# A change to a kernel

A Trainium2 kernel in Tile for eight cores. Each change is traced through the code before it is run; then its result is given, and at the end why.

## The inputs

From the reference program:

~~~python
kernel_name = 'mk_xattn_seq_d1_seqx_r4_086c36'
~~~

The reference program's inputs, by name, type and shape, before any split over the cores:

~~~text
x: bfloat16 [8, 256, 256]
ctx_1024: bfloat16 [8, 77, 256]
L0_xattn_wq: bfloat16 [256, 256]
L0_xattn_bq: bfloat16 [256]
L0_xattn_wk: bfloat16 [256, 256]
L0_xattn_bk: bfloat16 [256]
L0_xattn_wv: bfloat16 [256, 256]
L0_xattn_bv: bfloat16 [256]
L0_xattn_wo: bfloat16 [256, 256]
L0_xattn_bo: bfloat16 [256]
L0_xattn_ln1_g: bfloat16 [256]
L0_xattn_ln1_b: bfloat16 [256]
L0_xattn_ln2_g: bfloat16 [256]
L0_xattn_ln2_b: bfloat16 [256]
L0_xattn_w1: bfloat16 [256, 1024]
L0_xattn_b1: bfloat16 [1024]
L0_xattn_w2: bfloat16 [1024, 256]
L0_xattn_b2: bfloat16 [256]
~~~

## The kernel

This version passes the check below.

~~~python
import concourse.bass as bass
import concourse.tile as tile
from concourse import mybir
from concourse.kernels.custom_comms.operand import get_peer_info
from concourse.libnrt import ArmIdentity
from concourse.masks import make_identity
BF = mybir.dt.bfloat16
F32 = mybir.dt.float32
I32 = mybir.dt.int32
ALU = mybir.AluOpType
ACTF = mybir.ActivationFunctionType
AX = mybir.AxisListType
POOL = mybir.EngineType.Pool
NODE = 128
SK = 77
HD = 16
E = 256
EPS = 1e-5
P = 128
def input_shard_spec():
    batch = ("core_a", "core_b", "hbm")
    return {"x": (batch, None, None), "ctx_1024": (batch, None, None)}
def kernel(tc: tile.TileContext, ins: dict, outs: list) -> None:
    nc = tc.nc
    out = outs[0]
    w = {k.replace("L0_xattn_", ""): v for k, v in ins.items()}
    with (
        tc.sbuf_pool(name="sb", bufs=1) as sb,
        tc.psum_pool(name="ps", bufs=1) as ps,
    ):
        recv = [sb.tile([P, 8, E], BF, name=f"recv{h}") for h in range(2)]
        yo = [sb.tile([P, E], BF, name=f"yo{h}") for h in range(2)]
        x = sb.tile([P, 2, E], BF, name="x")
        ctx = sb.tile([P, E], BF, name="ctx")
        wq = sb.tile([P, 2, E], BF, name="wq")
        wk = sb.tile([P, 2, E], BF, name="wk")
        wv = sb.tile([P, 2, E], BF, name="wv")
        wo = sb.tile([P, 2, E], BF, name="wo")
        w1 = sb.tile([P, 2, 4 * E], BF, name="w1")
        w2 = sb.tile([P, 8, E], BF, name="w2")
        col = {k: sb.tile([P, 2], BF, name=f"c_{k}") for k in ("ln1_g", "ln1_b", "bq", "bk", "ln2_g", "ln2_b")}
        b1r = sb.tile([P, 4 * E], BF, name="b1r")
        ones = sb.tile([P, P], BF, name="ones")
        bc = {k: sb.tile([P, E], BF, name=f"r_{k}") for k in ("bv", "bo", "b2")}
        def wview(a):
            return a[:, :].rearrange("(k p) n -> p k n", p=P)
        def cview(a):
            return a[:].rearrange("(m p) -> p m", p=P)
        def load_row(eng, k):
            eng.dma_start(out=bc[k][:], in_=w[k][:].unsqueeze(0).to_broadcast([P, E]))
        nc.gpsimd.memset(b1r[:], 0.0)
        nc.sync.dma_start(out=x[:], in_=w["x"][0].rearrange("(t p) e -> p t e", p=P))
        nc.scalar.dma_start(out=ctx[:SK], in_=w["ctx_1024"][0])
        nc.gpsimd.dma_start(out=col["ln1_g"][:], in_=cview(w["ln1_g"]))
        nc.sync.dma_start(out=wk[:], in_=wview(w["wk"]))
        nc.scalar.dma_start(out=wq[:], in_=wview(w["wq"]))
        nc.gpsimd.dma_start(out=col["ln1_b"][:], in_=cview(w["ln1_b"]))
        nc.sync.dma_start(out=wv[:], in_=wview(w["wv"]))
        nc.sync.dma_start(out=col["bk"][:], in_=cview(w["bk"]))
        nc.scalar.dma_start(out=col["bq"][:], in_=cview(w["bq"]))
        load_row(nc.sync, "bv")
        nc.sync.dma_start(out=wo[:], in_=wview(w["wo"]))
        load_row(nc.sync, "bo")
        nc.sync.dma_start(out=w1[:], in_=wview(w["w1"]))
        nc.sync.dma_start(out=w2[:], in_=wview(w["w2"]))
        nc.sync.dma_start(out=b1r[0:1, :], in_=w["b1"][:].unsqueeze(0))
        nc.sync.dma_start(out=col["ln2_g"][:], in_=cview(w["ln2_g"]))
        nc.sync.dma_start(out=col["ln2_b"][:], in_=cview(w["ln2_b"]))
        load_row(nc.sync, "b2")
        ident = sb.tile([P, P], BF, name="ident")
        make_identity(nc, ident[:])
        nc.gpsimd.memset(ones[:], 1.0)
        iot = sb.tile([P, 1], I32, name="iot")
        bit = sb.tile([P, 1], I32, name="bit")
        mask = sb.tile([P, 2], F32, name="mask")
        nc.gpsimd.iota(iot[:], pattern=[[0, 1]], base=0, channel_multiplier=1)
        nc.vector.tensor_scalar(bit[:], iot[:], 4, 1, ALU.logical_shift_right, ALU.bitwise_and)
        nc.vector.tensor_copy(mask[:, 1:2], bit[:])
        nc.vector.tensor_scalar(mask[:, 0:1], mask[:, 1:2], -1.0, 1.0, ALU.mult, ALU.add)
        nhalf = sb.tile([P, 3], F32, name="nhalf")
        nc.vector.memset(nhalf[:], -0.5)
        mneg = [sb.tile([P, 4, 32], BF, name=f"mneg{h}") for h in range(2)]
        for h in range(2):
            nc.vector.memset(mneg[h][:], 0.0)
        va = sb.tile([P, 16, HD + 1], BF, name="va")
        nc.gpsimd.memset(va[:, :, HD:], 1.0)
        for h in range(2):
            nc.gpsimd.memset(recv[h][:], 0.0)
        collective = tc.collective(
            replica_groups=[list(range(8))], shared_outs=[recv[0][:], recv[1][:]], sems=2
        )
        cc = collective.__enter__()
        st = sb.tile([P, 3, nc.vector.BN_STATS_DIM], F32, name="st")
        mv = sb.tile([P, 3, 2], F32, name="mv")
        ve = sb.tile([P, 3], F32, name="ve")
        rstd = sb.tile([P, 3], F32, name="rstd")
        nc.vector.memset(mv[:], 1.0)
        rows = [ctx[:SK], x[:, 0, :], x[:, 1, :]]
        npart = [SK, P, P]
        for i in range(3):
            n = npart[i]
            nc.vector.bn_stats(st[:n, i, :], rows[i])
            nc.vector.bn_aggr(mv[:n, i, :], st[:n, i, :])
        nc.vector.tensor_scalar(ve[:], mv[:, :, 1], EPS, None, ALU.add)
        nc.gpsimd.tensor_tensor(rstd[:], ve[:], nhalf[:], ALU.pow)
        ch = sb.tile([P, E], BF, name="ch")
        xh = sb.tile([P, 2, E], BF, name="xh")
        hats = [ch[:SK], xh[:, 0, :], xh[:, 1, :]]
        for i in range(3):
            n = npart[i]
            nc.vector.tensor_scalar(
                hats[i], rows[i], mv[:n, i, 0:1], rstd[:n, i : i + 1], ALU.subtract, ALU.mult
            )
        ctp = ps.tile([P, 2, P], BF, name="ctp", tag="t", bufs=4)
        cT = sb.tile([P, 2, SK], BF, name="cT")
        for k in range(2):
            nc.tensor.transpose(ctp[:, k, :SK], ch[:SK, k * P : (k + 1) * P], ident[:SK, :SK])
        for k in range(2):
            nc.vector.tensor_scalar(
                cT[:, k, :], ctp[:, k, :SK], col["ln1_g"][:, k : k + 1], col["ln1_b"][:, k : k + 1], ALU.mult, ALU.add
            )
        xtp = ps.tile([P, 2, E], BF, name="xtp", tag="t", bufs=4)
        xT = sb.tile([P, 2, E], BF, name="xT")
        for k in range(2):
            for t in range(2):
                nc.tensor.transpose(
                    xtp[:, k, t * P : (t + 1) * P], xh[:, t, k * P : (k + 1) * P], ident[:]
                )
            nc.vector.tensor_scalar(
                xT[:, k, :], xtp[:, k, :], col["ln1_g"][:, k : k + 1], col["ln1_b"][:, k : k + 1], ALU.mult, ALU.add
            )
        kps = ps.tile([P, 2, SK], F32, name="kps", tag="t", bufs=4)
        kq = sb.tile([P, 2, 2, SK], BF, name="kq")
        for m in range(2):
            for k in range(2):
                nc.tensor.matmul(
                    kps[:, m, :], wk[:, k, m * P : (m + 1) * P], cT[:, k, :], start=k == 0, stop=k == 1
                )
            nc.vector.scalar_tensor_tensor(
                kq[:, m, :, :],
                kps[:, m, :].unsqueeze(1).to_broadcast([P, 2, SK]),
                col["bk"][:, m : m + 1],
                mask[:, :].unsqueeze(2).to_broadcast([P, 2, SK]),
                ALU.add,
                ALU.mult,
            )
        qps = ps.tile([P, 2, E], F32, name="qps", tag="t", bufs=4)
        qT = sb.tile([P, 2, E], BF, name="qT")
        for m in range(2):
            for k in range(2):
                nc.tensor.matmul(
                    qps[:, m, :], wq[:, k, m * P : (m + 1) * P], xT[:, k, :], start=k == 0, stop=k == 1
                )
            nc.scalar.activation(qT[:, m, :], qps[:, m, :], ACTF.Identity, bias=col["bq"][:, m : m + 1])
        vps = ps.tile([P, E], F32, name="vps", tag="s", bufs=3)
        for k in range(2):
            nc.tensor.matmul(vps[:SK], cT[:, k, :], wv[:, k, :], start=k == 0, stop=k == 1)
        xbo = sb.tile([P, 2, E], F32, name="xbo")
        for t in range(2):
            nc.gpsimd.tensor_tensor(xbo[:, t, :], x[:, t, :], bc["bo"][:], ALU.add)
        pT = [sb.tile([P, 4, 4, P], BF, name=f"pT{h}") for h in range(2)]
        mT = [sb.tile([P, P], BF, name=f"mT{h}") for h in range(2)]
        for h in range(2):
            q = slice(h * P, (h + 1) * P)
            for j in range(4):
                r = slice(32 * j, 32 * j + 32)
                s = ps.tile([P, 4, SK], F32, name="s", tag="s", bufs=3)
                for m in range(2):
                    nc.tensor.matmul(
                        s[:, 2 * m : 2 * m + 2, :],
                        qT[r, m, q],
                        kq[r, m, :, :],
                        start=True,
                        stop=True,
                        tile_position=(32 * j, 0),
                    )
                nc.vector.tensor_reduce(mneg[h][:, j, 0:4], s[:], AX.X, ALU.max, negate=True)
            mtp = ps.tile([P, P], BF, name="mtp", tag="m", bufs=1)
            nc.tensor.transpose(mtp[:], mneg[h][:].rearrange("p a b -> p (a b)"), ident[:])
            nc.vector.tensor_copy(mT[h][:], mtp[:])
            for j in range(4):
                r = slice(32 * j, 32 * j + 32)
                sT = ps.tile([P, 4, P], F32, name="sT", tag="t", bufs=4)
                for i in range(4):
                    nc.tensor.matmul(
                        sT[:SK, i, :],
                        kq[r, i // 2, i % 2, :],
                        qT[r, i // 2, q],
                        start=i == 0,
                        stop=False,
                        skip_group_check=True,
                        tile_position=(32 * j, 0),
                    )
                for i in range(4):
                    nc.tensor.matmul(
                        sT[:SK, i, :],
                        ident[r, 32 * j + i : 32 * j + i + 1].to_broadcast([32, SK]),
                        mT[h][r, :],
                        start=False,
                        stop=i == 3,
                        skip_group_check=True,
                        tile_position=(32 * j, 0),
                    )
                nc.scalar.activation(pT[h][:SK, j, :, :], sT[:SK], ACTF.Exp, scale=0.25)
            if h == 0:
                nc.vector.tensor_tensor(
                    va[:SK, :, :HD],
                    vps[:SK].rearrange("p (a b) -> p a b", a=16),
                    bc["bv"][:SK].rearrange("p (a b) -> p a b", a=16),
                    ALU.add,
                )
        x2 = [sb.tile([P, E], F32, name=f"x2_{h}") for h in range(2)]
        x2b = [sb.tile([P, E], F32, name=f"x2b_{h}") for h in range(2)]
        yT = [sb.tile([P, 2, P], BF, name=f"yT{h}") for h in range(2)]
        nc.scalar.preload_act_table(ACTF.Gelu)
        for h in range(2):
            ops = ps.tile([P, 16, HD + 1], F32, name="ops", tag="s", bufs=3)
            for j in range(4):
                for i in range(4):
                    hd = 8 * (i // 2) + 2 * j + i % 2
                    nc.tensor.matmul(ops[:, hd, :], pT[h][:SK, j, i, :], va[:SK, hd, :], start=True, stop=True)
            rs = sb.tile([P, 16], F32, name=f"rs{h}")
            on = sb.tile([P, 16, HD], BF, name=f"on{h}")
            nc.vector.reciprocal(rs[:], ops[:, :, HD])
            nc.vector.tensor_tensor(
                on[:], ops[:, :, :HD], rs[:].unsqueeze(2).to_broadcast([P, 16, HD]), ALU.mult
            )
            otp = ps.tile([P, 2, P], BF, name="otp", tag="m", bufs=1)
            oT = sb.tile([P, 2, P], BF, name=f"oT{h}")
            onf = on[:].rearrange("p a b -> p (a b)")
            for k in range(2):
                nc.tensor.transpose(otp[:, k, :], onf[:, k * P : (k + 1) * P], ident[:])
            nc.vector.tensor_copy(oT[:], otp[:])
            aps = ps.tile([P, E], F32, name="aps", tag="s", bufs=3)
            for k in range(2):
                nc.tensor.matmul(aps[:], oT[:, k, :], wo[:, k, :], start=k == 0, stop=k == 1)
            nc.vector.tensor_tensor(x2[h][:], aps[:], xbo[:, h, :], ALU.add)
            st2 = sb.tile([P, nc.vector.BN_STATS_DIM], F32, name=f"st2{h}")
            mv2 = sb.tile([P, 2], F32, name=f"mv2{h}")
            ve2 = sb.tile([P, 1], F32, name=f"ve2{h}")
            rs2 = sb.tile([P, 1], F32, name=f"rs2{h}")
            yh = sb.tile([P, E], BF, name=f"yh{h}")
            nc.vector.bn_stats(st2[:], x2[h][:])
            nc.vector.bn_aggr(mv2[:], st2[:])
            nc.vector.tensor_scalar(ve2[:], mv2[:, 1:2], EPS, None, ALU.add)
            nc.gpsimd.tensor_tensor(rs2[:], ve2[:], nhalf[:, 0:1], ALU.pow)
            nc.vector.tensor_scalar(yh[:], x2[h][:], mv2[:, 0:1], rs2[:], ALU.subtract, ALU.mult)
            nc.gpsimd.tensor_tensor(x2b[h][:], x2[h][:], bc["b2"][:], ALU.add)
            ytp = ps.tile([P, 2, P], BF, name="ytp", tag="m", bufs=1)
            for k in range(2):
                nc.tensor.transpose(ytp[:, k, :], yh[:, k * P : (k + 1) * P], ident[:])
                nc.vector.tensor_scalar(
                    yT[h][:, k, :], ytp[:, k, :], col["ln2_g"][:, k : k + 1], col["ln2_b"][:, k : k + 1], ALU.mult, ALU.add
                )
        for h in range(2):
            hT = sb.tile([P, 8, P], BF, name=f"hT{h}")
            for g in range(2):
                hp = ps.tile([P, 4, P], F32, name="hp", tag="t", bufs=4)
                for mm in range(4):
                    m = 4 * g + mm
                    nc.tensor.matmul(
                        hp[:, mm, :], b1r[:, m * P : (m + 1) * P], ones[:],
                        start=mm == 0, stop=False, skip_group_check=True,
                    )
                for mm in range(4):
                    m = 4 * g + mm
                    for k in range(2):
                        nc.tensor.matmul(
                            hp[:, mm, :], w1[:, k, m * P : (m + 1) * P], yT[h][:, k, :],
                            start=False, stop=mm == 3 and k == 1, skip_group_check=True,
                        )
                nc.scalar.activation(hT[:, 4 * g : 4 * g + 4, :], hp[:], ACTF.Gelu)
            yps = ps.tile([P, E], F32, name="yps", tag="s", bufs=3)
            for m in range(8):
                nc.tensor.matmul(yps[:], hT[:, m, :], w2[:, m, :], start=m == 0, stop=m == 7)
            nc.vector.tensor_tensor(yo[h][:], yps[:], x2b[h][:], ALU.add)
        for arm in tc.SwitchCoreId([POOL], n=NODE):
            r = arm.logical % 8
            if r == 0:
                cc.wait_entry_barrier(synchronizes=[recv[0][:], recv[1][:]])
                total = 0
                for src in range(1, 8):
                    peer = _arm_of(arm.logical + src)
                    total += bin(get_peer_info(peer.pa, arm.pa).peer_dma_mask).count("1")
                for h in range(2):
                    cc.wait_inc(cc.sems[h], total, acquire=[recv[h][:]])
            else:
                to = _arm_of(arm.logical - r)
                info = get_peer_info(arm.pa, to.pa)
                for h in range(2):
                    cc.remote_dma(
                        recv[h][:, r, :],
                        yo[h][:],
                        remote_sem=cc.sems[h],
                        pid=info.peer_pid,
                        routing_id=info.peer_routing_id,
                        dma_engine_mask=info.peer_dma_mask,
                    )
        collective.__exit__(None, None, None)
        for h in range(2):
            q = slice(h * P, (h + 1) * P)
            nc.sync.dma_start(out=out[0, q, :], in_=yo[h][:])
            nc.sync.dma_start(out=out[1:8, q, :].rearrange("b p e -> p b e"), in_=recv[h][:, 1:8, :])
def _arm_of(logical):
    for k in range(NODE):
        a = ArmIdentity(k, n=NODE)
        if a.logical == logical:
            return a
    raise AssertionError(logical)
~~~

## The check

Each version is built for the chip and then run in the instruction-level simulator with its race detector on. The run must end, and the outputs must be finite and agree with the reference within bounds. A version can fail by a data race, a semaphore race, a deadlock, NaN or inf, wrong values, a read of memory that it has not written, or a refusal by the build. The simulator fills memory that was never written with NaN and refuses most reads of bytes that still belong to an earlier tile. Tile gives a tile its slot at its first write; tiles of one tag take their slots in the order in which the code first writes them, while other ready work may be reordered; a deadlock over slots is found when the kernel is built.

## Change 1, to the kernel above

~~~diff
--- before.py
+++ after.py
@@ -6,17 +6,21 @@
 from concourse.masks import make_identity
 BF = mybir.dt.bfloat16
 F32 = mybir.dt.float32
-I32 = mybir.dt.int32
 ALU = mybir.AluOpType
 ACTF = mybir.ActivationFunctionType
 AX = mybir.AxisListType
+ET = mybir.EngineType
 POOL = mybir.EngineType.Pool
 NODE = 128
 SK = 77
+KA = 64
+KB = SK - KA
+RB = 8 * KB
 HD = 16
 E = 256
 EPS = 1e-5
 P = 128
+WARM = 16
 def input_shard_spec():
     batch = ("core_a", "core_b", "hbm")
     return {"x": (batch, None, None), "ctx_1024": (batch, None, None)}
@@ -24,256 +28,389 @@
     nc = tc.nc
     out = outs[0]
     w = {k.replace("L0_xattn_", ""): v for k, v in ins.items()}
+    V, A, G, T, S = nc.vector, nc.scalar, nc.gpsimd, nc.tensor, nc.sync
     with (
         tc.sbuf_pool(name="sb", bufs=1) as sb,
         tc.psum_pool(name="ps", bufs=1) as ps,
     ):
         recv = [sb.tile([P, 8, E], BF, name=f"recv{h}") for h in range(2)]
-        yo = [sb.tile([P, E], BF, name=f"yo{h}") for h in range(2)]
-        x = sb.tile([P, 2, E], BF, name="x")
+        x = [sb.tile([P, E], BF, name=f"x{h}") for h in range(2)]
         ctx = sb.tile([P, E], BF, name="ctx")
         wq = sb.tile([P, 2, E], BF, name="wq")
         wk = sb.tile([P, 2, E], BF, name="wk")
         wv = sb.tile([P, 2, E], BF, name="wv")
         wo = sb.tile([P, 2, E], BF, name="wo")
         w1 = sb.tile([P, 2, 4 * E], BF, name="w1")
+        w1g = sb.tile([P, 2, 4 * E], BF, name="w1g")
         w2 = sb.tile([P, 8, E], BF, name="w2")
-        col = {k: sb.tile([P, 2], BF, name=f"c_{k}") for k in ("ln1_g", "ln1_b", "bq", "bk", "ln2_g", "ln2_b")}
+        col = {
+            k: sb.tile([P, 2], BF, name=f"c_{k}") for k in ("ln1_g", "ln1_b", "bq", "bk", "bv", "ln2_g", "ln2_b")
+        }
         b1r = sb.tile([P, 4 * E], BF, name="b1r")
+        bor = sb.tile([P, 2, E], BF, name="bor")
         ones = sb.tile([P, P], BF, name="ones")
-        bc = {k: sb.tile([P, E], BF, name=f"r_{k}") for k in ("bv", "bo", "b2")}
+        ident = sb.tile([P, P], BF, name="ident")
+        eps = sb.tile([P, 1], F32, name="eps")
+        dmy = sb.tile([P, E], BF, name="dmy")
+        mask8 = sb.tile([P, 8], BF, name="mask8")
+        maskB = sb.tile([P, 8], F32, name="maskB")
+        maskK = sb.tile([P, 8, 80], BF, name="maskK")
+        vA = sb.tile([P, 16, HD + 1], BF, name="vA")
+        vB = sb.tile([P, 16, HD + 1], BF, name="vB")
         def wview(a):
             return a[:, :].rearrange("(k p) n -> p k n", p=P)
         def cview(a):
             return a[:].rearrange("(m p) -> p m", p=P)
-        def load_row(eng, k):
-            eng.dma_start(out=bc[k][:], in_=w[k][:].unsqueeze(0).to_broadcast([P, E]))
-        nc.gpsimd.memset(b1r[:], 0.0)
-        nc.sync.dma_start(out=x[:], in_=w["x"][0].rearrange("(t p) e -> p t e", p=P))
-        nc.scalar.dma_start(out=ctx[:SK], in_=w["ctx_1024"][0])
-        nc.gpsimd.dma_start(out=col["ln1_g"][:], in_=cview(w["ln1_g"]))
-        nc.sync.dma_start(out=wk[:], in_=wview(w["wk"]))
-        nc.scalar.dma_start(out=wq[:], in_=wview(w["wq"]))
-        nc.gpsimd.dma_start(out=col["ln1_b"][:], in_=cview(w["ln1_b"]))
-        nc.sync.dma_start(out=wv[:], in_=wview(w["wv"]))
-        nc.sync.dma_start(out=col["bk"][:], in_=cview(w["bk"]))
-        nc.scalar.dma_start(out=col["bq"][:], in_=cview(w["bq"]))
-        load_row(nc.sync, "bv")
-        nc.sync.dma_start(out=wo[:], in_=wview(w["wo"]))
-        load_row(nc.sync, "bo")
-        nc.sync.dma_start(out=w1[:], in_=wview(w["w1"]))
-        nc.sync.dma_start(out=w2[:], in_=wview(w["w2"]))
-        nc.sync.dma_start(out=b1r[0:1, :], in_=w["b1"][:].unsqueeze(0))
-        nc.sync.dma_start(out=col["ln2_g"][:], in_=cview(w["ln2_g"]))
-        nc.sync.dma_start(out=col["ln2_b"][:], in_=cview(w["ln2_b"]))
-        load_row(nc.sync, "b2")
-        ident = sb.tile([P, P], BF, name="ident")
-        make_identity(nc, ident[:])
-        nc.gpsimd.memset(ones[:], 1.0)
-        iot = sb.tile([P, 1], I32, name="iot")
-        bit = sb.tile([P, 1], I32, name="bit")
-        mask = sb.tile([P, 2], F32, name="mask")
-        nc.gpsimd.iota(iot[:], pattern=[[0, 1]], base=0, channel_multiplier=1)
-        nc.vector.tensor_scalar(bit[:], iot[:], 4, 1, ALU.logical_shift_right, ALU.bitwise_and)
-        nc.vector.tensor_copy(mask[:, 1:2], bit[:])
-        nc.vector.tensor_scalar(mask[:, 0:1], mask[:, 1:2], -1.0, 1.0, ALU.mult, ALU.add)
-        nhalf = sb.tile([P, 3], F32, name="nhalf")
-        nc.vector.memset(nhalf[:], -0.5)
-        mneg = [sb.tile([P, 4, 32], BF, name=f"mneg{h}") for h in range(2)]
-        for h in range(2):
-            nc.vector.memset(mneg[h][:], 0.0)
-        va = sb.tile([P, 16, HD + 1], BF, name="va")
-        nc.gpsimd.memset(va[:, :, HD:], 1.0)
-        for h in range(2):
-            nc.gpsimd.memset(recv[h][:], 0.0)
+        def loadc(eng, k):
+            eng.dma_start(out=col[k][:], in_=cview(w[k]))
         collective = tc.collective(
             replica_groups=[list(range(8))], shared_outs=[recv[0][:], recv[1][:]], sems=2
         )
+        region = tc.manual_schedule(engines={ET.PE, ET.DVE, ET.Activation, ET.Pool, ET.SP})
+        region.__enter__()
+        S.dma_start(out=ctx[:SK], in_=w["ctx_1024"][0])
+        S.dma_start(out=x[0][:], in_=w["x"][0, 0:P, :])
+        S.dma_start(out=wk[:], in_=wview(w["wk"]))
+        S.dma_start(out=wq[:], in_=wview(w["wq"]))
+        S.dma_start(out=x[1][:], in_=w["x"][0, P : 2 * P, :])
+        A.preload_act_table_set("natural_log_exp_and_others")
+        loadc(A, "bk")
+        loadc(A, "bq")
+        loadc(G, "ln1_g")
+        loadc(G, "ln1_b")
+        V.memset(dmy[:], 0.0)
+        V.memset(eps[:], EPS)
+        V.memset(ones[:], 1.0)
+        V.memset(mask8[:], 1.0)
+        V.memset(maskB[:], 1.0)
+        V.memset(vA[:], 0.0)
+        V.memset(vA[0:KA, 0:16:2, HD:], 1.0)
+        V.memset(vA[KA:P, 1:16:2, HD:], 1.0)
+        V.memset(b1r[:], 0.0)
+        V.memset(bor[:], 0.0)
+        make_identity(nc, ident[:])
+        def band(t, n):
+            G.affine_select(
+                out=t[:], in_=t[:], compare_op=ALU.is_ge, fill=0.0, base=0, pattern=[[-n, 8]], channel_multiplier=1
+            )
+            G.affine_select(
+                out=t[:], in_=t[:], compare_op=ALU.is_ge, fill=0.0, base=n - 1, pattern=[[n, 8]], channel_multiplier=-1
+            )
+        band(mask8, HD)
+        band(maskB, KB)
+        V.tensor_copy(maskK[:], mask8[:].unsqueeze(2).to_broadcast([P, 8, 80]))
+        V.memset(recv[0][:, 1:8, :], 0.0)
+        V.memset(recv[1][:, 1:8, :], 0.0)
+        S.dma_start(out=wv[:], in_=wview(w["wv"]))
+        S.dma_start(out=w1[:], in_=wview(w["w1"]))
+        loadc(S, "ln2_g")
+        S.dma_start(out=wo[:], in_=wview(w["wo"]))
+        S.dma_start(out=bor[0:1, 0, :], in_=w["bo"][:].unsqueeze(0))
+        loadc(S, "bv")
+        loadc(S, "ln2_b")
+        S.dma_start(out=b1r[0:1, :], in_=w["b1"][:].unsqueeze(0))
+        S.dma_start(out=w2[:], in_=wview(w["w2"]))
+        S.dma_start(out=bor[0:1, 1, :], in_=w["b2"][:].unsqueeze(0))
         cc = collective.__enter__()
+        dps = ps.tile([P, E], F32, name="dps", tag="a1", bufs=1)
+        for _ in range(WARM):
+            T.matmul(dps[:], dmy[:, :P], dmy[:], start=True, stop=True)
         st = sb.tile([P, 3, nc.vector.BN_STATS_DIM], F32, name="st")
         mv = sb.tile([P, 3, 2], F32, name="mv")
-        ve = sb.tile([P, 3], F32, name="ve")
+        lv = sb.tile([P, 3], F32, name="lv")
         rstd = sb.tile([P, 3], F32, name="rstd")
-        nc.vector.memset(mv[:], 1.0)
-        rows = [ctx[:SK], x[:, 0, :], x[:, 1, :]]
+        rows = [ctx[:SK], x[0][:], x[1][:]]
+        hat = [sb.tile([P, E], BF, name=f"hat{i}") for i in range(3)]
         npart = [SK, P, P]
-        for i in range(3):
+        tT = [sb.tile([P, 2, npart[i]], BF, name=f"tT{i}") for i in range(3)]
+        def stats(i):
             n = npart[i]
-            nc.vector.bn_stats(st[:n, i, :], rows[i])
-            nc.vector.bn_aggr(mv[:n, i, :], st[:n, i, :])
-        nc.vector.tensor_scalar(ve[:], mv[:, :, 1], EPS, None, ALU.add)
-        nc.gpsimd.tensor_tensor(rstd[:], ve[:], nhalf[:], ALU.pow)
-        ch = sb.tile([P, E], BF, name="ch")
-        xh = sb.tile([P, 2, E], BF, name="xh")
-        hats = [ch[:SK], xh[:, 0, :], xh[:, 1, :]]
-        for i in range(3):
+            V.bn_stats(st[:n, i, :], rows[i])
+            V.bn_aggr(mv[:n, i, :], st[:n, i, :])
+            A.activation(lv[:n, i : i + 1], mv[:n, i, 1:2], ACTF.Ln, bias=eps[:n])
+            A.activation(rstd[:n, i : i + 1], lv[:n, i : i + 1], ACTF.Exp, scale=-0.5)
+        def norm(i):
             n = npart[i]
-            nc.vector.tensor_scalar(
-                hats[i], rows[i], mv[:n, i, 0:1], rstd[:n, i : i + 1], ALU.subtract, ALU.mult
-            )
-        ctp = ps.tile([P, 2, P], BF, name="ctp", tag="t", bufs=4)
-        cT = sb.tile([P, 2, SK], BF, name="cT")
+            V.tensor_scalar(
+                hat[i][:n], rows[i], mv[:n, i, 0:1], rstd[:n, i : i + 1], ALU.subtract, ALU.mult
+            )
+        gf = sb.tile([P, 2], F32, name="gf")
+        def flip(i, tag, bufs):
+            n = npart[i]
+            tp = ps.tile([P, 2, P], BF, name=f"tp{i}", tag=tag, bufs=bufs)
+            for k in range(2):
+                T.transpose(tp[:, k, :n], hat[i][:n, k * P : (k + 1) * P], ident[:n, :n])
+            V.tensor_scalar(
+                tT[i][:, 0, :], tp[:, 0, :n], col["ln1_g"][:, 0:1], col["ln1_b"][:, 0:1], ALU.mult, ALU.add
+            )
+            A.activation(
+                tT[i][:, 1, :], tp[:, 1, :n], ACTF.Identity, scale=gf[:, 1:2], bias=col["ln1_b"][:, 1:2]
+            )
+        qT = [sb.tile([P, 2, P], BF, name=f"qT{h}") for h in range(2)]
+        def project_q(h, tag, bufs):
+            qps = ps.tile([P, 2, P], F32, name=f"qps{h}", tag=tag, bufs=bufs)
+            for m in range(2):
+                for k in range(2):
+                    T.matmul(
+                        qps[:, m, :], wq[:, k, m * P : (m + 1) * P], tT[1 + h][:, k, :], start=k == 0, stop=k == 1
+                    )
+            V.tensor_scalar(qT[h][:, 0, :], qps[:, 0, :], col["bq"][:, 0:1], None, ALU.add)
+            A.activation(qT[h][:, 1, :], qps[:, 1, :], ACTF.Identity, bias=col["bq"][:, 1:2])
+        stats(0)
+        stats(1)
+        norm(0)
+        norm(1)
+        V.tensor_copy(gf[:], col["ln1_g"][:])
+        flip(0, "s", 2)
+        flip(1, "t", 3)
+        kps = ps.tile([P, 2, SK], F32, name="kps", tag="s", bufs=2)
+        kT = sb.tile([P, 2, SK], BF, name="kT")
+        kblk = [sb.tile([P, 8, 80], BF, name=f"kblk{m}") for m in range(2)]
+        for m in range(2):
+            for k in range(2):
+                T.matmul(kps[:, m, :], wk[:, k, m * P : (m + 1) * P], tT[0][:, k, :], start=k == 0, stop=k == 1)
+            A.activation(kT[:, m, :], kps[:, m, :], ACTF.Identity, bias=col["bk"][:, m : m + 1])
+        def spread(m, half):
+            hh = slice(4 * half, 4 * half + 4)
+            V.tensor_tensor(
+                kblk[m][:, hh, :SK],
+                kT[:, m, :].unsqueeze(1).to_broadcast([P, 4, SK]),
+                maskK[:, hh, :SK],
+                ALU.mult,
+            )
+        spread(0, 0)
+        project_q(0, "t", 3)
+        spread(0, 1)
+        mneg = [[sb.tile([P, 8], BF, name=f"mneg{h}{m}") for m in range(2)] for h in range(2)]
+        pA = [sb.tile([P, 2, 4, P], BF, name=f"pA{h}") for h in range(2)]
+        pB = [sb.tile([P, 2, P], BF, name=f"pB{h}") for h in range(2)]
+        sTm = {}
+        sTb = {}
+        def smax(h, m, half):
+            hh = slice(4 * half, 4 * half + 4)
+            s = ps.tile([P, 4, SK], F32, name="s", tag="s", bufs=2)
+            T.matmul(s[:], qT[h][:, m, :], kblk[m][:, hh, :SK], start=True, stop=True)
+            V.tensor_reduce(mneg[h][m][:, hh], s[:], AX.X, ALU.max, negate=True)
+        def scores(h, m):
+            sT = ps.tile([P, 4, P], F32, name="sT", tag="t", bufs=3)
+            sTm[h, m] = sT
+            for t in range(4):
+                T.matmul(
+                    sT[:, t, :], kblk[m][:, 2 * t : 2 * t + 2, :KA], qT[h][:, m, :],
+                    start=t == 0, stop=False, skip_group_check=True,
+                )
+        def scores_b(h, m):
+            if m == 0:
+                sTb[h] = ps.tile([P, 2, P], F32, name="sTb", tag="t", bufs=3)
+            T.matmul(
+                sTb[h][:RB, m, :], kblk[m][:, :, KA:SK], qT[h][:, m, :],
+                start=m == 0, stop=False, skip_group_check=True,
+            )
+        def shift(h, m, half):
+            for t in (2 * half, 2 * half + 1):
+                T.matmul(
+                    sTm[h, m][:, t, :],
+                    mneg[h][m][:, 2 * t : 2 * t + 2].unsqueeze(2).to_broadcast([P, 2, KA]),
+                    ident[:], start=False, stop=t == 3, skip_group_check=True,
+                )
+        def shift_b(h, m):
+            T.matmul(
+                sTb[h][:RB, m, :], mneg[h][m][:].unsqueeze(2).to_broadcast([P, 8, KB]),
+                ident[:], start=False, stop=m == 1, skip_group_check=True,
+            )
+        def expo(h, m):
+            A.activation(pA[h][:, m, :, :], sTm[h, m][:], ACTF.Exp, scale=0.25)
+        def expo_b(h):
+            A.activation(pB[h][:RB], sTb[h][:RB], ACTF.Exp, scale=0.25)
+        smax(0, 0, 0)
+        smax(0, 0, 1)
+        spread(1, 0)
+        spread(1, 1)
+        stats(2)
+        norm(2)
+        scores(0, 0)
+        smax(0, 1, 0)
+        smax(0, 1, 1)
+        shift(0, 0, 0)
+        shift(0, 0, 1)
+        expo(0, 0)
+        flip(2, "m", 1)
+        scores(0, 1)
+        project_q(1, "m", 1)
+        scores_b(0, 0)
+        scores_b(0, 1)
+        shift(0, 1, 0)
+        shift(0, 1, 1)
+        expo(0, 1)
+        shift_b(0, 0)
+        shift_b(0, 1)
+        expo_b(0)
+        vps = ps.tile([P, 2, E], F32, name="vps", tag="m", bufs=1)
         for k in range(2):
-            nc.tensor.transpose(ctp[:, k, :SK], ch[:SK, k * P : (k + 1) * P], ident[:SK, :SK])
+            T.matmul(
+                vps[:, 0, :], tT[0][:, k, :KA].unsqueeze(1).to_broadcast([P, 2, KA]), wv[:, k, :],
+                start=k == 0, stop=k == 1, skip_group_check=True,
+            )
         for k in range(2):
-            nc.vector.tensor_scalar(
-                cT[:, k, :], ctp[:, k, :SK], col["ln1_g"][:, k : k + 1], col["ln1_b"][:, k : k + 1], ALU.mult, ALU.add
-            )
-        xtp = ps.tile([P, 2, E], BF, name="xtp", tag="t", bufs=4)
-        xT = sb.tile([P, 2, E], BF, name="xT")
+            T.matmul(
+                vps[:RB, 1, :], tT[0][:, k, KA:SK].unsqueeze(1).to_broadcast([P, 8, KB]), wv[:, k, :],
+                start=False, stop=k == 1, skip_group_check=True,
+            )
+        vpa = vps[:, 0, :].rearrange("p (a b) -> p a b", a=16)
+        A.activation(vA[0:KA, 0:16:2, :HD], vpa[0:KA, 0:16:2, :], ACTF.Identity)
+        A.activation(vA[KA:P, 1:16:2, :HD], vpa[KA:P, 1:16:2, :], ACTF.Identity)
+        smax(1, 0, 0)
+        smax(1, 0, 1)
+        scores(1, 0)
+        for m in range(2):
+            V.tensor_copy(vB[:RB, 8 * m : 8 * m + 8, HD], maskB[:RB])
+            V.tensor_tensor(
+                vB[:RB, 8 * m : 8 * m + 8, :HD],
+                vps[:RB, 1, m * P : (m + 1) * P].rearrange("p (a b) -> p a b", a=8),
+                maskB[:RB].unsqueeze(2).to_broadcast([RB, 8, HD]),
+                ALU.mult,
+            )
+        smax(1, 1, 0)
+        smax(1, 1, 1)
+        shift(1, 0, 0)
+        shift(1, 0, 1)
+        expo(1, 0)
+        aps = [ps.tile([P, E], F32, name=f"aps{h}", tag=f"a{h}", bufs=1) for h in range(2)]
+        def residual(h):
+            T.matmul(aps[h][:], ident[:], x[h][:], start=True, stop=False, skip_group_check=True)
+            T.matmul(aps[h][:], ones[:], bor[:, 0, :], start=False, stop=False, skip_group_check=True)
+            for k in range(2):
+                T.matmul(
+                    aps[h][:], col["bv"][:, k : k + 1].to_broadcast([P, P]), wo[:, k, :],
+                    start=False, stop=False, skip_group_check=True,
+                )
+        on = [sb.tile([P, 16, HD], BF, name=f"on{h}") for h in range(2)]
+        oT = [sb.tile([P, 2, P], BF, name=f"oT{h}") for h in range(2)]
+        rs = [sb.tile([P, 16], F32, name=f"rs{h}") for h in range(2)]
+        tags = [("m", 1), ("s", 2)]
+        ops = {}
+        def attend(h):
+            tag, bufs = tags[h]
+            o = ps.tile([P, 16, HD + 1], F32, name=f"ops{h}", tag=tag, bufs=bufs)
+            ops[h] = o
+            for m in range(2):
+                for t in range(4):
+                    T.matmul(
+                        o[:, 8 * m + 2 * t : 8 * m + 2 * t + 2, :], pA[h][:, m, t, :],
+                        vA[:, 8 * m + 2 * t : 8 * m + 2 * t + 2, :],
+                        start=m == 0 and t == 0, stop=False, skip_group_check=True,
+                    )
+            for m in range(2):
+                T.matmul(
+                    o[:, 8 * m : 8 * m + 8, :], pB[h][:RB, m, :], vB[:RB, 8 * m : 8 * m + 8, :],
+                    start=False, stop=m == 1, skip_group_check=True,
+                )
+        def attend_norm(h):
+            o = ops[h]
+            V.reciprocal(rs[h][:], o[:, :, HD])
+            V.tensor_tensor(
+                on[h][:], o[:, :, :HD], rs[h][:].unsqueeze(2).to_broadcast([P, 16, HD]), ALU.mult
+            )
+        def project_o(h):
+            tag, bufs = tags[h]
+            otp = ps.tile([P, 2, P], BF, name=f"otp{h}", tag=tag, bufs=bufs)
+            onf = on[h][:].rearrange("p a b -> p (a b)")
+            for k in range(2):
+                T.transpose(otp[:, k, :], onf[:, k * P : (k + 1) * P], ident[:])
+            V.tensor_copy(oT[h][:], otp[:])
+            for k in range(2):
+                T.matmul(aps[h][:], oT[h][:, k, :], wo[:, k, :], start=False, stop=k == 1, skip_group_check=True)
+        st2 = sb.tile([P, 2, nc.vector.BN_STATS_DIM], F32, name="st2")
+        mv2 = sb.tile([P, 2, 2], F32, name="mv2")
+        rs2 = sb.tile([P, 2], F32, name="rs2")
+        ve2 = sb.tile([P, 2], F32, name="ve2")
+        nhalf = sb.tile([P, 1], F32, name="nhalf")
+        V.memset(nhalf[:], -0.5)
+        yh = [sb.tile([P, E], BF, name=f"yh{h}") for h in range(2)]
+        yT = [sb.tile([P, 2, P], BF, name=f"yT{h}") for h in range(2)]
+        hT = [sb.tile([P, 8, P], BF, name=f"hT{h}") for h in range(2)]
+        def ln2(h):
+            V.bn_stats(st2[:, h, :], aps[h][:])
+            V.bn_aggr(mv2[:, h, :], st2[:, h, :])
+            V.tensor_scalar(ve2[:, h : h + 1], mv2[:, h, 1:2], EPS, None, ALU.add)
+            G.tensor_tensor(rs2[:, h : h + 1], ve2[:, h : h + 1], nhalf[:], ALU.pow)
+        def ln2_norm(h):
+            V.tensor_scalar(yh[h][:], aps[h][:], mv2[:, h, 0:1], rs2[:, h : h + 1], ALU.subtract, ALU.mult)
+        def flip_y(h):
+            tag, bufs = tags[h]
+            ytp = ps.tile([P, 2, P], BF, name=f"ytp{h}", tag=tag, bufs=bufs)
+            for k in range(2):
+                T.transpose(ytp[:, k, :], yh[h][:, k * P : (k + 1) * P], ident[:])
+            V.tensor_copy(yT[h][:], ytp[:])
+            T.matmul(aps[h][:], ones[:], bor[:, 1, :], start=False, stop=False, skip_group_check=True)
+        hps = {}
+        def ffn1_bias(h, g):
+            hp = ps.tile([P, 4, P], F32, name="hp", tag="t", bufs=3)
+            hps[h, g] = hp
+            for mm in range(4):
+                m = 4 * g + mm
+                T.matmul(
+                    hp[:, mm, :], b1r[:, m * P : (m + 1) * P], ones[:],
+                    start=mm == 0, stop=False, skip_group_check=True,
+                )
+                for k in range(2):
+                    T.matmul(
+                        hp[:, mm, :], w1[:, k, m * P : (m + 1) * P], col["ln2_b"][:, k : k + 1].to_broadcast([P, P]),
+                        start=False, stop=False, skip_group_check=True,
+                    )
+        def ffn1(h, g):
+            hp = hps[h, g]
+            for mm in range(4):
+                m = 4 * g + mm
+                for k in range(2):
+                    T.matmul(
+                        hp[:, mm, :], w1g[:, k, m * P : (m + 1) * P], yT[h][:, k, :],
+                        start=False, stop=k == 1, skip_group_check=True,
+                    )
+                if mm % 2 == 1:
+                    A.activation(hT[h][:, m - 1 : m + 1, :], hp[:, mm - 1 : mm + 1, :], ACTF.Gelu)
+        def ffn2(h):
+            for m in range(8):
+                T.matmul(aps[h][:], hT[h][:, m, :], w2[:, m, :], start=False, stop=m == 7, skip_group_check=True)
+            A.activation(recv[h][:, 0, :P], aps[h][:, :P], ACTF.Identity)
+            V.tensor_copy(recv[h][:, 0, P:], aps[h][:, P:])
         for k in range(2):
-            for t in range(2):
-                nc.tensor.transpose(
-                    xtp[:, k, t * P : (t + 1) * P], xh[:, t, k * P : (k + 1) * P], ident[:]
-                )
-            nc.vector.tensor_scalar(
-                xT[:, k, :], xtp[:, k, :], col["ln1_g"][:, k : k + 1], col["ln1_b"][:, k : k + 1], ALU.mult, ALU.add
-            )
-        kps = ps.tile([P, 2, SK], F32, name="kps", tag="t", bufs=4)
-        kq = sb.tile([P, 2, 2, SK], BF, name="kq")
-        for m in range(2):
-            for k in range(2):
-                nc.tensor.matmul(
-                    kps[:, m, :], wk[:, k, m * P : (m + 1) * P], cT[:, k, :], start=k == 0, stop=k == 1
-                )
-            nc.vector.scalar_tensor_tensor(
-                kq[:, m, :, :],
-                kps[:, m, :].unsqueeze(1).to_broadcast([P, 2, SK]),
-                col["bk"][:, m : m + 1],
-                mask[:, :].unsqueeze(2).to_broadcast([P, 2, SK]),
-                ALU.add,
-                ALU.mult,
-            )
-        qps = ps.tile([P, 2, E], F32, name="qps", tag="t", bufs=4)
-        qT = sb.tile([P, 2, E], BF, name="qT")
-        for m in range(2):
-            for k in range(2):
-                nc.tensor.matmul(
-                    qps[:, m, :], wq[:, k, m * P : (m + 1) * P], xT[:, k, :], start=k == 0, stop=k == 1
-                )
-            nc.scalar.activation(qT[:, m, :], qps[:, m, :], ACTF.Identity, bias=col["bq"][:, m : m + 1])
-        vps = ps.tile([P, E], F32, name="vps", tag="s", bufs=3)
-        for k in range(2):
-            nc.tensor.matmul(vps[:SK], cT[:, k, :], wv[:, k, :], start=k == 0, stop=k == 1)
-        xbo = sb.tile([P, 2, E], F32, name="xbo")
-        for t in range(2):
-            nc.gpsimd.tensor_tensor(xbo[:, t, :], x[:, t, :], bc["bo"][:], ALU.add)
-        pT = [sb.tile([P, 4, 4, P], BF, name=f"pT{h}") for h in range(2)]
-        mT = [sb.tile([P, P], BF, name=f"mT{h}") for h in range(2)]
-        for h in range(2):
-            q = slice(h * P, (h + 1) * P)
-            for j in range(4):
-                r = slice(32 * j, 32 * j + 32)
-                s = ps.tile([P, 4, SK], F32, name="s", tag="s", bufs=3)
-                for m in range(2):
-                    nc.tensor.matmul(
-                        s[:, 2 * m : 2 * m + 2, :],
-                        qT[r, m, q],
-                        kq[r, m, :, :],
-                        start=True,
-                        stop=True,
-                        tile_position=(32 * j, 0),
-                    )
-                nc.vector.tensor_reduce(mneg[h][:, j, 0:4], s[:], AX.X, ALU.max, negate=True)
-            mtp = ps.tile([P, P], BF, name="mtp", tag="m", bufs=1)
-            nc.tensor.transpose(mtp[:], mneg[h][:].rearrange("p a b -> p (a b)"), ident[:])
-            nc.vector.tensor_copy(mT[h][:], mtp[:])
-            for j in range(4):
-                r = slice(32 * j, 32 * j + 32)
-                sT = ps.tile([P, 4, P], F32, name="sT", tag="t", bufs=4)
-                for i in range(4):
-                    nc.tensor.matmul(
-                        sT[:SK, i, :],
-                        kq[r, i // 2, i % 2, :],
-                        qT[r, i // 2, q],
-                        start=i == 0,
-                        stop=False,
-                        skip_group_check=True,
-                        tile_position=(32 * j, 0),
-                    )
-                for i in range(4):
-                    nc.tensor.matmul(
-                        sT[:SK, i, :],
-                        ident[r, 32 * j + i : 32 * j + i + 1].to_broadcast([32, SK]),
-                        mT[h][r, :],
-                        start=False,
-                        stop=i == 3,
-                        skip_group_check=True,
-                        tile_position=(32 * j, 0),
-                    )
-                nc.scalar.activation(pT[h][:SK, j, :, :], sT[:SK], ACTF.Exp, scale=0.25)
-            if h == 0:
-                nc.vector.tensor_tensor(
-                    va[:SK, :, :HD],
-                    vps[:SK].rearrange("p (a b) -> p a b", a=16),
-                    bc["bv"][:SK].rearrange("p (a b) -> p a b", a=16),
-                    ALU.add,
-                )
-        x2 = [sb.tile([P, E], F32, name=f"x2_{h}") for h in range(2)]
-        x2b = [sb.tile([P, E], F32, name=f"x2b_{h}") for h in range(2)]
-        yT = [sb.tile([P, 2, P], BF, name=f"yT{h}") for h in range(2)]
-        nc.scalar.preload_act_table(ACTF.Gelu)
-        for h in range(2):
-            ops = ps.tile([P, 16, HD + 1], F32, name="ops", tag="s", bufs=3)
-            for j in range(4):
-                for i in range(4):
-                    hd = 8 * (i // 2) + 2 * j + i % 2
-                    nc.tensor.matmul(ops[:, hd, :], pT[h][:SK, j, i, :], va[:SK, hd, :], start=True, stop=True)
-            rs = sb.tile([P, 16], F32, name=f"rs{h}")
-            on = sb.tile([P, 16, HD], BF, name=f"on{h}")
-            nc.vector.reciprocal(rs[:], ops[:, :, HD])
-            nc.vector.tensor_tensor(
-                on[:], ops[:, :, :HD], rs[:].unsqueeze(2).to_broadcast([P, 16, HD]), ALU.mult
-            )
-            otp = ps.tile([P, 2, P], BF, name="otp", tag="m", bufs=1)
-            oT = sb.tile([P, 2, P], BF, name=f"oT{h}")
-            onf = on[:].rearrange("p a b -> p (a b)")
-            for k in range(2):
-                nc.tensor.transpose(otp[:, k, :], onf[:, k * P : (k + 1) * P], ident[:])
-            nc.vector.tensor_copy(oT[:], otp[:])
-            aps = ps.tile([P, E], F32, name="aps", tag="s", bufs=3)
-            for k in range(2):
-                nc.tensor.matmul(aps[:], oT[:, k, :], wo[:, k, :], start=k == 0, stop=k == 1)
-            nc.vector.tensor_tensor(x2[h][:], aps[:], xbo[:, h, :], ALU.add)
-            st2 = sb.tile([P, nc.vector.BN_STATS_DIM], F32, name=f"st2{h}")
-            mv2 = sb.tile([P, 2], F32, name=f"mv2{h}")
-            ve2 = sb.tile([P, 1], F32, name=f"ve2{h}")
-            rs2 = sb.tile([P, 1], F32, name=f"rs2{h}")
-            yh = sb.tile([P, E], BF, name=f"yh{h}")
-            nc.vector.bn_stats(st2[:], x2[h][:])
-            nc.vector.bn_aggr(mv2[:], st2[:])
-            nc.vector.tensor_scalar(ve2[:], mv2[:, 1:2], EPS, None, ALU.add)
-            nc.gpsimd.tensor_tensor(rs2[:], ve2[:], nhalf[:, 0:1], ALU.pow)
-            nc.vector.tensor_scalar(yh[:], x2[h][:], mv2[:, 0:1], rs2[:], ALU.subtract, ALU.mult)
-            nc.gpsimd.tensor_tensor(x2b[h][:], x2[h][:], bc["b2"][:], ALU.add)
-            ytp = ps.tile([P, 2, P], BF, name="ytp", tag="m", bufs=1)
-            for k in range(2):
-                nc.tensor.transpose(ytp[:, k, :], yh[:, k * P : (k + 1) * P], ident[:])
-                nc.vector.tensor_scalar(
-                    yT[h][:, k, :], ytp[:, k, :], col["ln2_g"][:, k : k + 1], col["ln2_b"][:, k : k + 1], ALU.mult, ALU.add
-                )
-        for h in range(2):
-            hT = sb.tile([P, 8, P], BF, name=f"hT{h}")
-            for g in range(2):
-                hp = ps.tile([P, 4, P], F32, name="hp", tag="t", bufs=4)
-                for mm in range(4):
-                    m = 4 * g + mm
-                    nc.tensor.matmul(
-                        hp[:, mm, :], b1r[:, m * P : (m + 1) * P], ones[:],
-                        start=mm == 0, stop=False, skip_group_check=True,
-                    )
-                for mm in range(4):
-                    m = 4 * g + mm
-                    for k in range(2):
-                        nc.tensor.matmul(
-                            hp[:, mm, :], w1[:, k, m * P : (m + 1) * P], yT[h][:, k, :],
-                            start=False, stop=mm == 3 and k == 1, skip_group_check=True,
-                        )
-                nc.scalar.activation(hT[:, 4 * g : 4 * g + 4, :], hp[:], ACTF.Gelu)
-            yps = ps.tile([P, E], F32, name="yps", tag="s", bufs=3)
-            for m in range(8):
-                nc.tensor.matmul(yps[:], hT[:, m, :], w2[:, m, :], start=m == 0, stop=m == 7)
-            nc.vector.tensor_tensor(yo[h][:], yps[:], x2b[h][:], ALU.add)
+            G.tensor_scalar(w1g[:, k, :], w1[:, k, :], col["ln2_g"][:, k : k + 1], None, ALU.mult)
+        residual(0)
+        attend(0)
+        scores(1, 1)
+        scores_b(1, 0)
+        scores_b(1, 1)
+        shift(1, 1, 0)
+        shift(1, 1, 1)
+        expo(1, 1)
+        attend_norm(0)
+        shift_b(1, 0)
+        shift_b(1, 1)
+        expo_b(1)
+        A.preload_act_table(ACTF.Gelu)
+        residual(1)
+        project_o(0)
+        attend(1)
+        ln2(0)
+        attend_norm(1)
+        ln2_norm(0)
+        project_o(1)
+        ffn1_bias(0, 0)
+        flip_y(0)
+        ln2(1)
+        ffn1_bias(0, 1)
+        ffn1(0, 0)
+        ln2_norm(1)
+        flip_y(1)
+        ffn1_bias(1, 0)
+        ffn1(0, 1)
+        ffn1_bias(1, 1)
+        ffn1(1, 0)
+        ffn1(1, 1)
+        ffn2(0)
+        ffn2(1)
+        region.__exit__(None, None, None)
         for arm in tc.SwitchCoreId([POOL], n=NODE):
             r = arm.logical % 8
             if r == 0:
@@ -290,7 +427,7 @@
                 for h in range(2):
                     cc.remote_dma(
                         recv[h][:, r, :],
-                        yo[h][:],
+                        recv[h][:, 0, :],
                         remote_sem=cc.sems[h],
                         pid=info.peer_pid,
                         routing_id=info.peer_routing_id,
@@ -299,8 +436,7 @@
         collective.__exit__(None, None, None)
         for h in range(2):
             q = slice(h * P, (h + 1) * P)
-            nc.sync.dma_start(out=out[0, q, :], in_=yo[h][:])
-            nc.sync.dma_start(out=out[1:8, q, :].rearrange("b p e -> p b e"), in_=recv[h][:, 1:8, :])
+            nc.sync.dma_start(out=out[:, q, :].rearrange("b p e -> p b e"), in_=recv[h][:])
 def _arm_of(logical):
     for k in range(NODE):
         a = ArmIdentity(k, n=NODE)
~~~

### Trace

1. Hunks in order.
   - Constants: `KA`=64, `KB`=13, `RB`=104, `WARM`=16.
   - `yo` is dropped. `x` is split per half, and `w1g`, `bor`, masks and `vA`/`vB` are added.
   - `tc.collective(...)` is built early and entered later. A `manual_schedule` region over five engines opens before `__enter__` and closes before the switch.
   - Loads and memsets are reordered, with `recv[h]` cleared on slots 1..7 only.
   - PE warm-up goes into tag `a1`; LN1 uses Ln/Exp.
   - Scores use block-diagonal keys in tags `s`(2) and `t`(3).
   - V/attend/projection use tags `m`(1) and `s`(2) and banks `a0`, `a1`.
   - LN2, FFN and output go into `recv[h][:, 0, :]`, which `remote_dma` sends and the final DMA reads.

2. PSUM space: `a0` 1, `a1` 1, `s` 2, `t` 3, `m` 1 gives 8 banks of 8. The largest tiles, `sT`, `hp` and `vps`, are 512 fp32, exactly 2 KiB. It fits.

3. Slot deadlock with the order fixed by the code, tag `t`: tp1, qps0, sT(0,0) fill three slots. sT(0,1) needs tp1, read in `flip(1)`. sTb0 needs qps0, read in `project_q(0)`. sT(1,0) needs sT(0,0), released by `expo(0, 0)`. sT(1,1) needs `expo(0, 1)`, and sTb1 needs `expo_b(0)`. hp(0,0), hp(0,1), hp(1,0) need `expo(1, 0)`, `expo(1, 1)`, `expo_b(1)`. hp(1,1) needs both `ffn1(0, 0)` activations. Every release stands earlier in the code.

4. Tag `m`: tp2, qps1, vps, ops0, otp0, ytp0. Could ops0 wait on a later reader of vps? The `vB` loop is printed before `attend(0)`, so no. otp0 follows `attend_norm(0)`. Tag `s`: tp0, kps, eight `s`, then ops1, otp1, ytp1. The first `s` needs `flip(0)`, the second the two `kT` activations; ytp1 needs ops1, read in `attend_norm(1)`. `dps` has no reader and precedes `aps[1]`. No cycle.

5. Accumulation bits in sT: `start=t == 0` clears the whole bank, and t=1..3 overwrite their columns. The four shifts then add. For sTb, m=0 on 104 partitions touches all four quadrants and clears the bank; m=1 overwrites its own columns, and the shifts add. The Trainium skill's PSUM page states that a `first_mm` clears the 2 KiB bank over the written quadrants. In `vps`, k=0 clears; slot 1 with `start=False` overwrites, then adds. Sound.

6. `ops`: 16×17 fp32 is 1088 bytes. The first matmul clears, the next seven overwrite pairs of heads (34 columns), and the pB matmuls add 136 columns each. `aps[h]`: `residual` starts, and nothing else starts in that bank before `ffn2`. `dps` is done before `aps[1]` starts. LN2 reads the partial sum after `project_o`; `flip_y` adds b2 only after `ln2_norm` in code, so the read precedes the write.

7. Head mapping: the `kblk` columns for t are heads 2t and 2t+1, 64 keys each, so output partition is 64a+key. `vps[:, 0]` has its keys duplicated the same way, and `vA` keeps even heads on 0..63 and odd on 64..127, including the ones column; all other bytes are zeroed first. For pB, partition is 13h+key; `maskB` keeps p-13h>=0 and 12-p+13h>=0, so head 7 covers 91..103. `vB[:RB]` is fully written: column 16 by the copy, 0..15 by the product.

8. `kblk` padding 77..79 is never written; reads use `:KA`, `KA:SK` or `:SK`, all inside 77. `spread(0,0)` and `spread(0,1)` precede `smax(0,0,·)`; `spread(1,·)` precedes `smax(0,1,·)`. `mneg` halves are both written before `shift_b`. The shift of -max multiplies identity: output (key row, query q) gets mneg[q, head], the same value for A and B keys, so the denominator is consistent.

9. Algebra: bv leaves V and enters as bv·wo, valid because normalized weights sum to one. `col["bv"]` broadcast as stationary gives sum over p of bv[p]·wo[p,n] on each row. `bor` has row 0 loaded over a zeroed tile, so ones·bor gives the bias. ln2_g goes into `w1g` by row k*128+p, matching `cview`; ln2_b through w1 is added per hidden column. `Ln(var+eps)` then `Exp(-0.5·)` is rsqrt.

10. Engine legality: Pool touches only SBUF (`w1g`, masks, `rs2`). Each VectorE op has at most one PSUM input; no engine other than PE writes PSUM. The transpose of 77 columns zeroes a half-word at column 77, unread. The stationary operands have 128 or 104 columns. The ACT scale uses fp32 `gf`. Activations after the Gelu preload are Gelu and Identity; every Exp and Ln precedes it.

11. Bank conflicts: `ffn2` ends with ScalarE reading `aps[h][:, :P]` and VectorE reading the other half of the same bank. The Trainium skill's PSUM page counts read against read as a collision. Does anything order them? Both are accesses to one tile, and Tile serializes same-bank accesses of two engines within a tensor; the region names only engines for order and prints no removal of waits. The same holds for `flip`, `project_q`, and `ffn1`, where PE writes mm=2 while ACT reads 0..1.

12. Collective: `recv[h][:, 1:8, :]` is cleared before `collective.__enter__()`, so a peer's data cannot be overwritten by a clear ordered before readiness. Slot 0 is written inside the collective by `ffn2`; peers write only slots r=1..7, so bytes are disjoint. Slot 0 is complete (ACT 0..127, DVE 128..255) before `remote_dma` reads it, by Tile's tracking. The root's increments total unchanged: seven sources per semaphore.

13. Final DMA: `out[:, q, :]` with `recv[h][:]`, eight slots. Slot 0 is the local result, the others received or zero; on nonroot cores the contents match the old version. All bytes are written.

14. Context order: the region enters before the collective and exits before it, so nesting is not last-in-first-out, and building the collective precedes the first write to `recv`. Neither has a printed line that refuses it.

15. Weighing: slots, bits, mapping and first writes all close. The riskiest new access is the `ffn2` write into slot 0 of a shared output while the collective is open; the disjoint slot index `recv[h][:, r, :]` with r≥1 closes it. What remains is builder behaviour around the interleaved contexts. The forecast is a pass.

Verdict before the run: it passes the check (chance of passing: 77 in 100).

### Result

The version was refused by the build.

~~~text
AssertionError: matmul: the stationary operand (lhsT) lowers to [[640, 128], [80, 2], [1, 64]], which must be a [K, M] pattern with exactly one free dimension (got 3 dims including the partition dim); slice or rearrange lhsT so its free dims merge (the compiler back end: "RHS AP can only have one free dimension")
~~~

## Trying a fix

The message rejects a stationary operand whose pattern is `[[640, 128], [80, 2], [1, 64]]`. Row pitch 640 is 8*80, so this is `kblk[m][:, 2 * t : 2 * t + 2, :KA]` in `scores`: two heads 80 elements apart, 64 keys each. Since 80 is not 64, the free dims cannot merge. Step 10 counted 128 or 104 columns but not dimensions. Change 1 brought in the same slip at five more places: `kblk[m][:, :, KA:SK]` in `scores_b`, both `mneg` broadcasts in `shift` and `shift_b`, and both `tT[0]` broadcasts for `vps`, where a zero step sits beside a unit step. The repair tried here supplies packed columns in the same order. Repacking only `kblk` would serve neither slice, and the broadcasts are given real copies here, so flat tiles are filled beside the producers of `kblk` and `mneg` and, for `tT[0]`, just before the `vps` matmuls; the moving reads of `kblk` stay.

~~~diff
--- before.py
+++ after.py
@@ -167,4 +167,12 @@
         kT = sb.tile([P, 2, SK], BF, name="kT")
         kblk = [sb.tile([P, 8, 80], BF, name=f"kblk{m}") for m in range(2)]
+        kA = [sb.tile([P, 8 * KA], BF, name=f"kA{m}") for m in range(2)]
+        kB = [sb.tile([P, RB], BF, name=f"kB{m}") for m in range(2)]
+        tA = sb.tile([P, 2, P], BF, name="tA")
+        tB = sb.tile([P, 2, RB], BF, name="tB")
+        def pack(dst, half, n, src):
+            V.tensor_copy(
+                dst[:, 4 * half * n : 4 * (half + 1) * n].rearrange("p (a b) -> p a b", a=4), src
+            )
         for m in range(2):
             for k in range(2):
@@ -179,8 +187,12 @@
                 ALU.mult,
             )
+            pack(kA[m], half, KA, kblk[m][:, hh, :KA])
+            pack(kB[m], half, KB, kblk[m][:, hh, KA:SK])
         spread(0, 0)
         project_q(0, "t", 3)
         spread(0, 1)
         mneg = [[sb.tile([P, 8], BF, name=f"mneg{h}{m}") for m in range(2)] for h in range(2)]
+        mA = [[sb.tile([P, 8 * KA], BF, name=f"mA{h}{m}") for m in range(2)] for h in range(2)]
+        mB = [[sb.tile([P, RB], BF, name=f"mB{h}{m}") for m in range(2)] for h in range(2)]
         pA = [sb.tile([P, 2, 4, P], BF, name=f"pA{h}") for h in range(2)]
         pB = [sb.tile([P, 2, P], BF, name=f"pB{h}") for h in range(2)]
@@ -192,4 +204,6 @@
             T.matmul(s[:], qT[h][:, m, :], kblk[m][:, hh, :SK], start=True, stop=True)
             V.tensor_reduce(mneg[h][m][:, hh], s[:], AX.X, ALU.max, negate=True)
+            pack(mA[h][m], half, KA, mneg[h][m][:, hh].unsqueeze(2).to_broadcast([P, 4, KA]))
+            pack(mB[h][m], half, KB, mneg[h][m][:, hh].unsqueeze(2).to_broadcast([P, 4, KB]))
         def scores(h, m):
             sT = ps.tile([P, 4, P], F32, name="sT", tag="t", bufs=3)
@@ -197,5 +211,5 @@
             for t in range(4):
                 T.matmul(
-                    sT[:, t, :], kblk[m][:, 2 * t : 2 * t + 2, :KA], qT[h][:, m, :],
+                    sT[:, t, :], kA[m][:, t * P : (t + 1) * P], qT[h][:, m, :],
                     start=t == 0, stop=False, skip_group_check=True,
                 )
@@ -204,5 +218,5 @@
                 sTb[h] = ps.tile([P, 2, P], F32, name="sTb", tag="t", bufs=3)
             T.matmul(
-                sTb[h][:RB, m, :], kblk[m][:, :, KA:SK], qT[h][:, m, :],
+                sTb[h][:RB, m, :], kB[m][:], qT[h][:, m, :],
                 start=m == 0, stop=False, skip_group_check=True,
             )
@@ -211,10 +225,10 @@
                 T.matmul(
                     sTm[h, m][:, t, :],
-                    mneg[h][m][:, 2 * t : 2 * t + 2].unsqueeze(2).to_broadcast([P, 2, KA]),
+                    mA[h][m][:, t * P : (t + 1) * P],
                     ident[:], start=False, stop=t == 3, skip_group_check=True,
                 )
         def shift_b(h, m):
             T.matmul(
-                sTb[h][:RB, m, :], mneg[h][m][:].unsqueeze(2).to_broadcast([P, 8, KB]),
+                sTb[h][:RB, m, :], mB[h][m][:],
                 ident[:], start=False, stop=m == 1, skip_group_check=True,
             )
@@ -246,13 +260,22 @@
         shift_b(0, 1)
         expo_b(0)
+        for k in range(2):
+            V.tensor_copy(
+                tA[:, k, :].rearrange("p (a b) -> p a b", a=2),
+                tT[0][:, k, :KA].unsqueeze(1).to_broadcast([P, 2, KA]),
+            )
+            V.tensor_copy(
+                tB[:, k, :].rearrange("p (a b) -> p a b", a=8),
+                tT[0][:, k, KA:SK].unsqueeze(1).to_broadcast([P, 8, KB]),
+            )
         vps = ps.tile([P, 2, E], F32, name="vps", tag="m", bufs=1)
         for k in range(2):
             T.matmul(
-                vps[:, 0, :], tT[0][:, k, :KA].unsqueeze(1).to_broadcast([P, 2, KA]), wv[:, k, :],
+                vps[:, 0, :], tA[:, k, :], wv[:, k, :],
                 start=k == 0, stop=k == 1, skip_group_check=True,
             )
         for k in range(2):
             T.matmul(
-                vps[:RB, 1, :], tT[0][:, k, KA:SK].unsqueeze(1).to_broadcast([P, 8, KB]), wv[:, k, :],
+                vps[:RB, 1, :], tB[:, k, :], wv[:, k, :],
                 start=False, stop=k == 1, skip_group_check=True,
             )
~~~

All six operands now have one free dimension of 128 or 104 adjacent elements, in the former order, with unchanged values. Each copy stands before the matmul that reads it. The new tiles take under 10 KiB of a partition and no PSUM, so no slot order changes. The build stopped at the first `scores`, so everything after it is untested: the accumulation into read banks, the collective's contexts and the race detector could still show a second fault. Chance of passing: 66 in 100.

The patched version passed the check.

The run confirms that packed stationary operands pass the build, and that accumulation, collective and race detector hold for the check; the patched version was not run on a chip. The patch cures the fault and keeps the change's layout. It gives up feeding these slices and broadcasts straight to the matmuls as stationary operands: VectorE gains 28 copies. The five sites beyond `scores` were mended in the same run, so none is proven alone.

## Why change 1 failed

The rule comes from the message: a stationary operand is a [K, M] pattern with one free dim. Two free dims of more than one element each merge only where the outer step equals the inner step times the inner count; a dim of one element drops out. Before the change every lhsT met this, as in `kq[r, i // 2, i % 2, :]` and the single column `to_broadcast([32, SK])`. The new `col["bv"][:, k : k + 1].to_broadcast([P, P])` meets it too.

On a chip. The build refuses this version, so no program exists and nothing reaches a chip.

The trace in hindsight. Step 10 stopped short: "The stationary operands have 128 or 104 columns." The count is right, but the step never wrote out the [step, count] pairs. Step 8 handled the padding only as unwritten bytes and did not compare the head step of 80 with the 64 or 13 keys that a slice takes; without the padding the step would be 77, which does not merge either. Step 7 saw the keys "duplicated the same way" without asking how a repeat of step 0 around a run of step 1 becomes one dim. Step 15 left only "builder behaviour around the interleaved contexts" open, while the operand patterns were unchecked.

Writing out lhsT for each matmul and comparing it with the earlier kernel's would have found all six sites. The slot, bit and collective steps (3 to 6 and 12) did not decide the result, and the patched version's pass bears them out for the check.

To carry over. When a matmul's stationary operand (outside DoubleRow) becomes a multi-dim slice or a broadcast, write its [step, count] pairs, drop the free dims of count 1, and check that the rest merge into one: where no step is 0, each outer step must equal the inner step times the inner count, and a broadcast's step of 0 should be on the only free dim left.
